# Block 1's residual load split into per-chunk DMAs spread between the last raw weight loads, with the residual semaphore thresholds re-based

A Trainium2 kernel in raw Bass, reviewed for correctness before it was run.

## The reference

~~~python
import numpy as np
import jax
import jax.numpy as jnp
def _softmax(x, axis=-1):
    return jax.nn.softmax(x, axis=axis)
def _gelu(x):
    return jax.nn.gelu(x, approximate=True)
def _silu(x):
    return jax.nn.silu(x)
def _sigmoid(x):
    return jax.nn.sigmoid(x)
def _layernorm(x, axis=-1, eps=1e-05):
    m = jnp.mean(x, axis=axis, keepdims=True)
    v = jnp.var(x, axis=axis, keepdims=True)
    return (x - m) / jnp.sqrt(v + eps)
def _scatter_add(tgt, idx, src, axis=0):
    return tgt.at[idx].add(src)
def _segment_sum(src, seg, n):
    return jax.ops.segment_sum(src, seg, n)
kernel_name = 'mk_recurrent_d1_jaxref_r8_9c4b99'
def setup_inputs(seed: int=0):
    np.random.seed(seed)
    _w = jnp.asarray
    def _L0_attn_setup():
        import jax, jax.numpy as jnp
        import numpy as np
        N_STATE = 64
        SEQ_L = 512
        BATCH, HCH = (16, 64)
        DT_MIN, DT_MAX = (0.001, 0.1)
        def _make_DPLR_HiPPO(N):
            P = np.sqrt(1 + 2 * np.arange(N))
            A = P[:, None] * P[None, :]
            A = np.tril(A) - np.diag(np.arange(N))
            nhippo = -A
            p = 0.5 * np.sqrt(2 * np.arange(1, N + 1) + 1.0)
            q = 2 * p
            S = nhippo + p[:, None] * q[None, :]
            Lambda, V = np.linalg.eig(S)
            Vc = V.conj().T
            p_t = Vc @ p
            q_t = Vc @ q.conj()
            return (Lambda, p_t, q_t, Vc)
        def _ri(z):
            return np.stack([z.real, z.imag], axis=-1).astype(np.float32)
        def _cplx(x_ri):
            return x_ri[..., 0] + 1j * x_ri[..., 1]
        def _s4_kernel(Lambda, p, q, B, Ct, step, L):
            Omega = jnp.exp(-2j * jnp.pi * (jnp.arange(L) / L))
            g = 2.0 / step * ((1.0 - Omega) / (1.0 + Omega))
            c = 2.0 / (1.0 + Omega)
            denom = g[:, None] - Lambda[None, :]
            cauchy = lambda v: (v[None, :] / denom).sum(-1)
            k00 = cauchy(Ct.conj() * B)
            k01 = cauchy(Ct.conj() * p)
            k10 = cauchy(q.conj() * B)
            k11 = cauchy(q.conj() * p)
            at_roots = c * (k00 - k01 * (1.0 / (1.0 + k11)) * k10)
            return jnp.fft.ifft(at_roots, L).real
        key = jax.random.key(seed)
        k_u, k_ct, k_b, k_d, k_ls = jax.random.split(key, 5)
        Lambda, p, q, Vc = _make_DPLR_HiPPO(N_STATE)
        u = jax.random.normal(k_u, (BATCH, HCH, SEQ_L), dtype=jnp.float32)
        Ct_ri = jax.random.normal(k_ct, (1, N_STATE, 2), dtype=jnp.float32) / np.sqrt(N_STATE)
        Bp = jax.random.normal(k_b, (N_STATE, 1), dtype=jnp.float32) / np.sqrt(N_STATE)
        D = jax.random.uniform(k_d, (1,), dtype=jnp.float32)
        log_step = jax.random.uniform(k_ls, (1,), dtype=jnp.float32, minval=np.log(DT_MIN), maxval=np.log(DT_MAX))
        return {'u': u, 'Lambda_ri': jnp.asarray(_ri(Lambda)), 'p_ri': jnp.asarray(_ri(p)), 'q_ri': jnp.asarray(_ri(q)), 'Vc_ri': jnp.asarray(_ri(Vc)), 'Ct_ri': Ct_ri, 'Bp': Bp, 'D': D, 'log_step': log_step}
    _L0_attn_in = _L0_attn_setup()
    def _L0_ffn_setup():
        import jax, jax.numpy as jnp
        import numpy as np
        DIM = 512
        HID = 1376
        R = 16
        SCALING = 32.0 / 16.0
        def _lora_linear(x, w, a, b):
            base = jnp.einsum('bsd,od->bso', x, w)
            low = jnp.einsum('bsr,or->bso', jnp.einsum('bsd,rd->bsr', x, a), b)
            return base + low * SCALING
        key = jax.random.key(seed)
        ks = jax.random.split(key, 10)
        s_in = 1.0 / np.sqrt(DIM)
        s_hid = 1.0 / np.sqrt(HID)
        return {'x': jax.random.normal(ks[0], (4, 256, DIM), jnp.float32), 'w1': jax.random.normal(ks[1], (HID, DIM), jnp.float32) * s_in, 'w3': jax.random.normal(ks[2], (HID, DIM), jnp.float32) * s_in, 'w2': jax.random.normal(ks[3], (DIM, HID), jnp.float32) * s_hid, 'lora_A1': jax.random.normal(ks[4], (R, DIM), jnp.float32) * s_in, 'lora_B1': jax.random.normal(ks[5], (HID, R), jnp.float32) * 0.02, 'lora_A3': jax.random.normal(ks[6], (R, DIM), jnp.float32) * s_in, 'lora_B3': jax.random.normal(ks[7], (HID, R), jnp.float32) * 0.02, 'lora_A2': jax.random.normal(ks[8], (R, HID), jnp.float32) * s_hid, 'lora_B2': jax.random.normal(ks[9], (DIM, R), jnp.float32) * 0.02}
    _L0_ffn_in = _L0_ffn_setup()
    _d = {'L0_attn_u': _L0_attn_in['u'], 'L0_attn_Lambda_ri': _L0_attn_in['Lambda_ri'], 'L0_attn_p_ri': _L0_attn_in['p_ri'], 'L0_attn_q_ri': _L0_attn_in['q_ri'], 'L0_attn_Vc_ri': _L0_attn_in['Vc_ri'], 'L0_attn_Ct_ri': _L0_attn_in['Ct_ri'], 'L0_attn_Bp': _L0_attn_in['Bp'], 'L0_attn_D': _L0_attn_in['D'], 'L0_attn_log_step': _L0_attn_in['log_step'], 'L0_ffn_w1': _L0_ffn_in['w1'], 'L0_ffn_w3': _L0_ffn_in['w3'], 'L0_ffn_w2': _L0_ffn_in['w2'], 'L0_ffn_lora_A1': _L0_ffn_in['lora_A1'], 'L0_ffn_lora_B1': _L0_ffn_in['lora_B1'], 'L0_ffn_lora_A3': _L0_ffn_in['lora_A3'], 'L0_ffn_lora_B3': _L0_ffn_in['lora_B3'], 'L0_ffn_lora_A2': _L0_ffn_in['lora_A2'], 'L0_ffn_lora_B2': _L0_ffn_in['lora_B2']}
    _x0 = _d['L0_attn_u']
    _d['L0_attn_u'] = jax.random.normal(jax.random.fold_in(jax.random.key(seed), 1), (2, 1024, 512), dtype=_x0.dtype)
    del _x0
    return _d
def reference(L0_attn_u, L0_attn_Lambda_ri, L0_attn_p_ri, L0_attn_q_ri, L0_attn_Vc_ri, L0_attn_Ct_ri, L0_attn_Bp, L0_attn_D, L0_attn_log_step, L0_ffn_w1, L0_ffn_w3, L0_ffn_w2, L0_ffn_lora_A1, L0_ffn_lora_B1, L0_ffn_lora_A3, L0_ffn_lora_B3, L0_ffn_lora_A2, L0_ffn_lora_B2):
    def _L0_attn_ref(u, Lambda_ri, p_ri, q_ri, Vc_ri, Ct_ri, Bp, D, log_step):
        import jax, jax.numpy as jnp
        import numpy as np
        N_STATE = 64
        SEQ_L = 512
        BATCH, HCH = (16, 64)
        DT_MIN, DT_MAX = (0.001, 0.1)
        def _make_DPLR_HiPPO(N):
            P = np.sqrt(1 + 2 * np.arange(N))
            A = P[:, None] * P[None, :]
            A = np.tril(A) - np.diag(np.arange(N))
            nhippo = -A
            p = 0.5 * np.sqrt(2 * np.arange(1, N + 1) + 1.0)
            q = 2 * p
            S = nhippo + p[:, None] * q[None, :]
            Lambda, V = np.linalg.eig(S)
            Vc = V.conj().T
            p_t = Vc @ p
            q_t = Vc @ q.conj()
            return (Lambda, p_t, q_t, Vc)
        def _ri(z):
            return np.stack([z.real, z.imag], axis=-1).astype(np.float32)
        def _cplx(x_ri):
            return x_ri[..., 0] + 1j * x_ri[..., 1]
        def _s4_kernel(Lambda, p, q, B, Ct, step, L):
            Omega = jnp.exp(-2j * jnp.pi * (jnp.arange(L) / L))
            g = 2.0 / step * ((1.0 - Omega) / (1.0 + Omega))
            c = 2.0 / (1.0 + Omega)
            denom = g[:, None] - Lambda[None, :]
            cauchy = lambda v: (v[None, :] / denom).sum(-1)
            k00 = cauchy(Ct.conj() * B)
            k01 = cauchy(Ct.conj() * p)
            k10 = cauchy(q.conj() * B)
            k11 = cauchy(q.conj() * p)
            at_roots = c * (k00 - k01 * (1.0 / (1.0 + k11)) * k10)
            return jnp.fft.ifft(at_roots, L).real
        L = u.shape[-1]
        Lambda = _cplx(Lambda_ri)
        p = _cplx(p_ri)
        q = _cplx(q_ri)
        Vc = _cplx(Vc_ri)
        Ct = _cplx(Ct_ri).reshape(-1)
        B = (Vc @ Bp.astype(Vc.dtype)).reshape(-1)
        step = jnp.exp(log_step)[0]
        K = _s4_kernel(Lambda, p, q, B, Ct, step, L).astype(u.dtype)
        n = 2 * L
        y = jnp.fft.irfft(jnp.fft.rfft(u, n=n) * jnp.fft.rfft(K, n=n), n=n)[..., :L]
        return y + D[0] * u
    def _L0_ffn_ref(x, w1, w3, w2, lora_A1, lora_B1, lora_A3, lora_B3, lora_A2, lora_B2):
        import jax, jax.numpy as jnp
        import numpy as np
        DIM = 512
        HID = 1376
        R = 16
        SCALING = 32.0 / 16.0
        def _lora_linear(x, w, a, b):
            base = jnp.einsum('bsd,od->bso', x, w)
            low = jnp.einsum('bsr,or->bso', jnp.einsum('bsd,rd->bsr', x, a), b)
            return base + low * SCALING
        h1 = _lora_linear(x, w1, lora_A1, lora_B1)
        h3 = _lora_linear(x, w3, lora_A3, lora_B3)
        g = jax.nn.silu(h1) * h3
        return _lora_linear(g, w2, lora_A2, lora_B2)
    x = L0_attn_u
    xn = _layernorm(x, axis=-1)
    s = _L0_attn_ref(xn, L0_attn_Lambda_ri, L0_attn_p_ri, L0_attn_q_ri, L0_attn_Vc_ri, L0_attn_Ct_ri, L0_attn_Bp, L0_attn_D, L0_attn_log_step)
    g = _silu(_L0_ffn_ref(xn, L0_ffn_w1, L0_ffn_w3, L0_ffn_w2, L0_ffn_lora_A1, L0_ffn_lora_B1, L0_ffn_lora_A3, L0_ffn_lora_B3, L0_ffn_lora_A2, L0_ffn_lora_B2))
    x = x + s * g
    return x
_drawn_inputs = setup_inputs
def setup_inputs(seed=0):
    import zlib
    import numpy as np
    out = dict(_drawn_inputs(seed))
    spreads = {}
    factors = {'L0_attn_Lambda_ri': 8.0,
     'L0_attn_p_ri': 8.0,
     'L0_attn_q_ri': 8.0,
     'L0_attn_Vc_ri': 8.0,
     'L0_attn_Ct_ri': 8.0,
     'L0_attn_Bp': 8.0,
     'L0_ffn_lora_A1': 3.743,
     'L0_ffn_lora_B1': 3.766,
     'L0_ffn_lora_A3': 2.892,
     'L0_ffn_lora_B3': 2.887,
     'L0_ffn_lora_A2': 2.92,
     'L0_ffn_lora_B2': 2.964}
    for name, (base, spread) in spreads.items():
        noise = np.random.default_rng([zlib.crc32(name.encode()), seed]).standard_normal(out[name].shape)
        drawn = base * np.exp(spread * noise) if base else spread * noise
        out[name] = jnp.asarray(drawn.astype(out[name].dtype))
    for name, factor in factors.items():
        out[name] = (out[name] * factor).astype(out[name].dtype)
    return out
~~~

## The kernel before

This version passed the check below.

Parts that the change does not touch are left out, as marked.

~~~python
from contextlib import ExitStack
import numpy as np
import concourse.bass as bass
from concourse import mybir
ALU = mybir.AluOpType
ACT = mybir.ActivationFunctionType
AXIS = mybir.AxisListType
F32 = mybir.dt.float32
F32R = mybir.dt.float32r
P = 128
D = 512
HID = 1376
R = 16
LORA_SCALE = 2.0
ROWS = 2048
NS = 64
BLK = 512
NBLK = ROWS // BLK
RT = BLK // P
DC = D // P
HT = (HID + P - 1) // P
EPS = 1e-5
COS, MASK, SIGN, MINUS_HALF, EULER, MINUS_ONE, EPSILON, EYE = 0, 8, 10, 11, 13, 14, 18, 20
MINUS_LOG_STEP, TWO_OVER_STEP, MINUS_RE, MINUS_IM = 0, 1, 2, 3
def hs(j):
    return min(P, HID - j * P)
PAIRED_FROM = 3
# ... lines 28 to 41 left out
LINE = 256
def tile_units(t0):
    return -(-group(t0)[1] * 4 // LINE) * LINE // 4
JOINT = HT - 2
LAST = HID - (HT - 1) * P
APART = P // 2
SHARED = LAST - APART
JOINT_COLS = 2 * group(JOINT)[1]
JOINT_HI = {1: 0, 3: P + LAST}
JOINT_GATE, JOINT_LAST, JOINT_UP = (0, 2 * P + 2 * P), (P, 3 * P + 2 * P), (2 * P, 4 * P + 2 * P)
JOINT_APART = 3 * P
# ... lines 53 to 67 left out
PART_AT = [sum(part_cols(u) for u in range(t)) for t in range(HT)]
EARLY_TILES, EARLY_UNITS = 2, slice(2 * P, 5 * P)
WIDE = EARLY_UNITS.stop - EARLY_UNITS.start
REST = HID - EARLY_UNITS.stop
EARLY_ST, EARLY_MV = 2 * D + EARLY_TILES * P, D + 2 * WIDE
LATE_ST, LATE_MV = HID - EARLY_TILES * P, 2 * REST
EARLY_COLS = EARLY_ST + EARLY_MV
LORA_COLS = EARLY_COLS + LATE_ST + LATE_MV
STACK_PARTS = ((0, EARLY_ST), (EARLY_ST, EARLY_COLS), (EARLY_COLS, EARLY_COLS + LATE_ST), (EARLY_COLS + LATE_ST, LORA_COLS))
# ... lines 77 to 87 left out
FIRST_COLS = {1: 2 * D, 3: 2 * D + 2 * P}
LORA_FIRST = 2 * D + 4 * P
LANES_EARLY, LANES = EARLY_COLS * R // P, LORA_COLS * R // P
STACK = ((1, 0), (0, 1), (0, 0))
STACK_STEP = P // R
FACTORS_BY_DVE = 832
PLAIN = {1: 1, 3: 1, 2: -1}
A_FIRST = {1: 0, 3: D}
FOLD_FIRST = [(1, 0), (3, 0), (1, 1), (3, 1)]
# ... lines 97 to 106 left out
FOLDS = FOLD_FIRST + [f for j in range(HT) for p in ("gate", "up", "down") for f in folds(p, j)]
FOLD_NO = {f: n for n, f in enumerate(FOLDS)}
POOL_LO = [(1, 3), (3, 3), (3, 4)]
DVE_LO = [f for f in FOLDS if f not in POOL_LO]
NORM_AT_FIRST = {(HT - 1, "up"): (0,), (HT - 1, "down"): (1,), "out": (2, 3)}
SPLIT_AT_FIRST = {(HT - 1, "down"): (0,), "out": (1, 2, 3)}
NORM_AT = {(5, "down"): (0,), (6, "down"): (1,), (7, "down"): (2,), (8, "down"): (3,), "out": ()}
SPLIT_AT = {(6, "down"): (0,), (7, "down"): (1,), (8, "down"): (2,), (9, "down"): (3,), "out": ()}
MOMENTS_AT_FIRST = {(4, "down"): (0,), (5, "down"): (1,), (6, "down"): (2, 3)}
MOMENTS_AT = {(r, "down"): (r,) for r in range(RT)}
RECIPROCAL_AT = [(2, "down"), (3, "down")]
KAPPA_AT = (4, "down")
K_PRODUCTS_AT = {(7, "gate"): (0, 1, 2), (7, "up"): (3,)}
K_SUMS_AT = {(7, "up"): slice(0, 2), (8, "gate"): slice(2, 4)}
TOEPLITZ_AT, TOEPLITZ_LO_AT = (9, "down"), (10, "gate")
K_PARTS = D // P
# ... lines 123 to 130 left out
def spare_table():
    table, count = {}, [0, 0]
    for n, use in enumerate(spare_uses()):
        table[use] = (n % 2, count[n % 2])
        count[n % 2] += 1
# ... lines 136 to 138 left out
SPARE = spare_table()
# ... lines 140 to 144 left out
def s4_constants():
    L = D
# ... lines 147 to 155 left out
    powers = np.tile([-0.5, -0.5, np.e, -1.0, -1.0, -1.0, -1.0, EPS, EPS], (P, 1))
# ... lines 157 to 163 left out
def build(nc, x, xT, w1, w3, w2, lora, lora_early, lora_late, s4_lanes, s4_vc, s4_bp, s4_scalars, trig, lanes, dft, outT):
    ctx = ExitStack()
    with ctx:
# ... lines 167 to 177 left out
        xt_off = top[0]
        xt = put("xt", [P, 2, 2, DC, BLK], F32R, LINE)
        ghl = put("ghl", [P, 2, BLK], F32R, LINE)
        ups = put("ups", [LAST, BLK])
        tzs = put("tzs", [P, 2, D], F32R, LINE)
        lora_off = top[0]
        lst = put("lora_stack", [P, LORA_COLS], F32R)
        xn_off = top[0]
        xn = put("xn", [P, RT, D])
        g = put("g", [P, BLK])
        tz = put("tz", [P, D])
        lane_c = put("lane_c", [P, EYE + P])
# ... lines 190 to 205 left out
        assert base + top[0] <= nc.sbuf_usable_end
        xnt = at("normal_rows", [P, 2, 2, DC, BLK], xt_off)
        raw = at("raw", [P, 6, BLK], xt_off + 2 * DC * BLK * 4)
        coef_row = at("coef_row", [P, D], xt_off + (2 * DC + 6) * BLK * 4)
        lr = at("lora_first", [P, LORA_FIRST], W13_AT[1, 7])
        spread = at("lora_spread", [P, LANES], W13_AT[3, 3])
# ... lines 212 to 224 left out
        half_res = (xn_off - lora_off) // 4
        xres = at("xres", [P, half_res + DC * BLK], lora_off)
        gate = at("gate", [P, 2, BLK], lora_off + DC * BLK * 4)
        rows_next = at("rows_next", [P, 2, D], lora_off + (DC + 2) * BLK * 4)
        scale_rows = at("scale_rows", [P, 2, BLK], lora_off + (DC + 4) * BLK * 4)
        assert lora_off + (DC + 6) * BLK * 4 <= xn_off
        rows_tile = 9
        rows_1 = at("rows_1", [P, RT, D], W13_AT[1, rows_tile])
        k_row = nc.dram_tensor("k_row", [1, P + D], F32, kind="Internal")
        k_dram = nc.dram_tensor("k_scratch", [P, P + D], F32, kind="Internal")
        coef_dram = nc.dram_tensor("coef_scratch", [D], F32, kind="Internal")
        scales_dram = nc.dram_tensor("scales_scratch", [2, BLK], F32, kind="Internal")
        def bank(name):
            return ctx.enter_context(nc.psum_tensor(name, [P, BLK], F32))
# ... lines 239 to 242 left out
        OUT_ORDER, LAST_ORDER = (3, 2, 1, 0), (3, 0, 1, 2)
        HALVES = (slice(0, BLK // 2), slice(BLK // 2, BLK))
        last_halves = (conv[LAST_ORDER[3]], f[LAST_ORDER[0]])
        def sem(name):
            return ctx.enter_context(nc.semaphore(name))
# ... lines 248 to 253 left out
        s4_in, trig_in, bvec_in, dft_in = sem("s4_in"), sem("trig_in"), sem("bvec_in"), sem("dft_in")
        res0_in, res_in = sem("res0_in"), sem("res_in")
        scale_rows_in, tz_in = sem("scale_rows_in"), sem("tz_in")
        out_done, scales_stored, k_stored = sem("out_done"), sem("scales_stored"), sem("k_stored")
# ... lines 258 to 286 left out
            return [(joint[:, c0:c1, JOINT_LAST[1] + LAST:JOINT_LAST[1] + LAST + n], slice(0, n),
                     joint[:, c0:c1, JOINT_HI[3]:JOINT_HI[3] + n]),
                    (joint[:, c0:c1, JOINT_APART + APART:JOINT_APART + P], slice(n, n + APART),
                     joint[:, c0:c1, JOINT_APART:JOINT_APART + APART])]
        def w13_tile(kind, j, hl):
            t0 = group(j)[0]
            if t0 == JOINT:
                s = (JOINT_GATE if kind == 1 else JOINT_UP)[hl]
                return joint[:, :, s:s + P]
            n = DC * tile_units(t0)
            s = W13_AT[kind, t0] // 4 + hl * n
            u = (j - t0) * P
            return w13[:, s:s + n].rearrange("p (c u) -> p c u", c=DC)[:, :, u:u + P]
        def folded(kind, j, hl):
            if kind == 2:
                return w2f[0:hs(j), j, hl, :]
            t0, units = group(j)
            chunks = part_chunks(j)
            if t0 == JOINT:
                s = JOINT_HI[kind] if hl == 0 else JOINT_GATE[1]
                return joint[:, chunks[0]:chunks[-1] + 1, s:s + units]
            n = DC * tile_units(t0)
            s = W13_AT[kind, t0] // 4 + hl * n
            return w13[:, s:s + n].rearrange("p (c u) -> p c u", c=DC)[:, chunks[0]:chunks[-1] + 1, 0:units]
        def raw_slot(kind, j):
            return (kind - 1) * 2 + j % 2
        def raw_tile(kind, j):
            s = raw_slot(kind, j)
            if kind == 2:
                return raw[0:hs(j), s, :]
            return raw[:, s, 0:part_cols(j)].rearrange("p (c u) -> p c u", u=group(j)[1])
        def fold_cols(kind, j):
            return D if kind == 2 else part_cols(j)
        def wait_split(eng, kind, j):
            if (kind, j) in POOL_LO:
                eng.wait_ge(wlo_pool, POOL_LO.index((kind, j)) + 1)
            else:
                eng.wait_ge(wlo_done, DVE_LO.index((kind, j)) + 1)
        def resid(par, c):
            return xres[:, bass.ds(par * half_res + c * BLK, BLK)]
        def stack_rows(n, part):
            cols = slice(*STACK_PARTS[part])
            return lst[n:P:STACK_STEP, cols].bitcast(F32).rearrange("r (k c) -> r k c", k=P // R)
        def spread_part(hl, part):
            c0, c1 = STACK_PARTS[part]
            return spread_hl[:, hl, c0 * R // P:c1 * R // P].bitcast(F32)
        def gate_last(n):
            return gate[:, n, :] if n < 2 else rows_next[:, n - 2, :]
        def row_tile(b, r):
            if isinstance(b, int) and b < 2:
                return (xn, rows_1)[b][:, r, :]
            return rows_next[:, r % 2, :]
        def wait_residual(eng, b):
            if isinstance(b, int) and b == 0:
                eng.wait_ge(res0_in, 16)
            else:
                eng.wait_ge(res_in, 16 * b)
        def wait_group(eng, kind, j):
            for t in range(group(j)[0], group_end(j) + 1):
                wait_split(eng, kind, t)
        block = ctx.enter_context(nc.Block())
        @block.sync
        def _(sync):
            def load_rows(b, pair):
                src = x[bass.ds(b * BLK, BLK), :].rearrange("(p r) d -> p r d", r=RT)[:, 2 * pair:2 * pair + 2, :]
                if isinstance(b, int) and b < 2:
                    dst = rows_1[:, 2 * pair:2 * pair + 2, :]
                else:
                    sync.wait_ge(stats_done, b * RT + 2 * pair)
                    dst = rows_next[:, :, :]
                sync.dma_start(dst, src).then_inc(rows_in[pair], 16)
            def store_scales(b):
                sync.wait_ge(shift_ready, b * (RT // 2))
                sync.dma_start(scales_dram[:, :].rearrange("k (p r) -> p k r", r=RT), scales[:, :, :]) \
                    .then_inc(scales_stored, 16)
            def spread_scales(b):
                sync.wait_ge(scales_stored, 16 * b)
                row = bass.AP(tensor=scales_dram, offset=0, ap=[[0, P], [BLK, 2], [1, BLK]])
                sync.dma_start(scale_rows[:, :, :], row).then_inc(scale_rows_in, 16)
            def load_raw(kind, j):
                if j >= 2:
                    wait_split(sync, kind, j - 2)
                if kind == 2:
                    src = w2[j * P:j * P + hs(j), :]
                else:
                    src = (w1 if kind == 1 else w3)[:, PART_AT[j]:PART_AT[j] + part_cols(j)]
                s = raw_slot(kind, j)
                dst = raw[0:hs(j), s, :] if kind == 2 else raw[:, s, 0:part_cols(j)]
                sync.dma_start(dst, src).then_inc(raw_in[s], 16)
            def load_residual(b, par):
                dst = xres[:, bass.ds(par * half_res, DC * BLK)].rearrange("p (c r) -> p c r", c=DC)
                src = xT[:, :, bass.ds(b * BLK, BLK)]
                sync.dma_start(dst, src).then_inc(res0_in if isinstance(b, int) and b == 0 else res_in, 16)
            def store(b, par):
                for n, c in enumerate(OUT_ORDER):
                    sync.wait_ge(res_done, b * DC + n + 1)
                    sync.dma_start(outT[c * P:(c + 1) * P, bass.ds(b * BLK, BLK)], resid(par, c)).then_inc(out_done, 16)
            def load_tile(r):
                sync.dma_start(xn[:, r, :], x[r * P:(r + 1) * P, :]).then_inc(x_in[r], 16)
            load_tile(0)
            sync.wait_ge(factors_dve, 1)
            sync.wait_ge(factors_pool, 1)
            sync.dma_start(lr[0:P:STACK_STEP, :], lora).then_inc(lora_in, 16)
            sync.dma_start(lane_c[:, :], lanes).then_inc(const_in, 16)
            load_raw(1, 0)
            load_tile(3)
            load_raw(3, 0)
            sync.dma_start(spread[:, 0:LANES_EARLY], lora_early).then_inc(spread_in, 16)
            for kind, j in FOLD_FIRST[2:] + [(2, 0)]:
                load_raw(kind, j)
            sync.dma_start(lane_d[:, :], s4_lanes).then_inc(s4_in, 16)
            sync.dma_start(scal[:, :], s4_scalars.to_broadcast([P, 2])).then_inc(s4_in, 16)
            sync.dma_start(bp_sb[:, :], s4_bp.to_broadcast([P, NS])).then_inc(bvec_in, 16)
            sync.dma_start(vc_sb[:, :, :], s4_vc).then_inc(bvec_in, 16)
            sync.dma_start(spread[:, LANES_EARLY:LANES], lora_late).then_inc(late_in, 16)
            sync.wait_ge(spread_lo, 1)
            sync.wait_ge(stack_cleared, 2)
            for n, (st, _) in enumerate(STACK):
                sync.dma_start(stack_rows(n, 0), spread_part(st, 0)).then_inc(early_st_in, 16)
            early = [(1, 2), (3, 2), (1, 3), (2, 1), (3, 3)]
            for kind, j in early[:2]:
                load_raw(kind, j)
            sync.dma_start(trig_sb[:, :, :].rearrange("p a l -> p (a l)"), trig.to_broadcast([P, 2 * D])) \
                .then_inc(trig_in, 16)
            for kind, j in early[2:]:
                load_raw(kind, j)
            later = [f_ for f_ in FOLDS[len(FOLD_FIRST):] if f_ not in early + [(2, 0)]]
            for kind, j in later[:6]:
                load_raw(kind, j)
            load_rows(1, 0)
            load_rows(1, 1)
            for kind, j in later[6:14]:
                load_raw(kind, j)
            sync.dma_start(dft_sb[:, :, :], dft).then_inc(dft_in, 16)
            for kind, j in later[14:17]:
                load_raw(kind, j)
            sync.wait_ge(xt_turned, RT)
            load_residual(1, 1)
            for kind, j in later[17:]:
                load_raw(kind, j)
            store_scales(1)
            sync.wait_ge(fold_ready, len(FOLDS))
            spread_scales(1)
            load_residual(0, 0)
            store(0, 0)
            with sync.Fori(1, NBLK - 1) as b:
                load_rows(b + 1, 0)
                sync.wait_ge(out_done, b * (DC * 16))
                load_residual(b + 1, (b + 1) % 2)
                load_rows(b + 1, 1)
                store_scales(b + 1)
                spread_scales(b + 1)
                store(b, b % 2)
            b, par = NBLK - 1, (NBLK - 1) % 2
            parts = [(c, slice(0, BLK)) for c in LAST_ORDER[:3]] + [(LAST_ORDER[3], cols) for cols in HALVES]
            for i, (c, cols) in enumerate(parts):
                sync.wait_ge(res_done, b * DC + i + 1)
                sync.dma_start(outT[c * P:(c + 1) * P, b * BLK + cols.start:b * BLK + cols.stop], resid(par, c)[:, cols]) \
                    .then_inc(out_done, 16)
            sync.wait_ge(out_done, (NBLK * DC + 1) * 16)
        @block.scalar
        def _(act):
            def fold_hi(kind, j):
                act.wait_ge(fold_added, FOLD_NO[kind, j] + 1)
                if (kind, j) == (1, rows_tile):
                    act.wait_ge(stats_done, 2 * RT)
                nc.scalar.copy(folded(kind, j, 0), raw_tile(kind, j)).then_inc(whi_done, 1)
            def rows_hi(r):
                act.wait_ge(xt_turned, r + 1)
                nc.scalar.copy(xt[:, 0, 0, :, r * P:(r + 1) * P],
                               f[r][:, :].rearrange("p (c u) -> p c u", c=DC)).then_inc(xhi_done, 1)
            def next_hi(b, c, par):
                act.wait_ge(normed, (b - 1) * DC + c + 1)
                nc.scalar.copy(xt[:, par, 0, c, :], xnt[:, par, 1, c, :]).then_inc(xhi_done, 1)
            def hidden(b, j):
                t = b * HT + j
                act.wait_ge(h1_ready, t + 1)
                if not (isinstance(b, int) and t == 0):
                    act.wait_ge(glo_done, t)
                if j == HT - 1:
                    nc.scalar.activation(g[0:LAST, :], h1[0:LAST, :], ACT.Silu).then_inc(silu_done, 1)
                    if not isinstance(b, int) or b > 0:
                        act.wait_ge(g_done, b * HT)
                    nc.scalar.copy(ups[APART:LAST, :], h1[LAST:P, :]).then_inc(shared_moved, 1)
                    return
                nc.scalar.activation(g[:, :], h1[:, :], ACT.Silu).then_inc(silu_done, 1)
            def move_apart(b):
                act.wait_ge(h3_ready, b * HT + HT)
                nc.scalar.copy(ups[0:APART, :], h3[APART:P, :]).then_inc(apart_moved, 1)
            def hidden_hi(b, j):
                t = b * HT + j
                if j == HT - 1:
                    move_apart(b)
                act.wait_ge(g_done, t + 1)
                if j > 0:
                    act.wait_ge(g_used, b * (HT - 1) + j)
                elif not isinstance(b, int) or b > 0:
# ... lines 484 to 492 left out
            def last_gate(b):
                act.wait_ge(res_done, b * DC)
                for n, c in enumerate(LAST_ORDER):
                    act.wait_ge(f_ready, b * DC + n + 1)
                    nc.scalar.activation(gate_last(n), f[c][:, :], ACT.Silu).then_inc(gate_done, 1)
            def out_gate(b):
                for n, c in enumerate(OUT_ORDER):
                    e = b * DC + n
                    act.wait_ge(f_ready, e + 1)
# ... lines 502 to 504 left out
            def body(b, par_next, first, last):
                norm_at = NORM_AT_FIRST if first else NORM_AT
                for j in range(HT):
                    for place in ("gate", "up", "down"):
                        if place == "gate" and not (first and j == 0):
                            hidden(b, j)
                        if first:
# ... lines 512 to 515 left out
                        for c in () if last else norm_at.get((j, place), ()):
                            next_hi(b + 1, c, par_next)
                        if first and (j, place) == (1, "gate"):
                            act.wait_ge(trig_in, 16)
                            act.wait_ge(small_ready, 1)
                            for out, trig_row, n in ((den_re, 1, MINUS_RE), (den_im, 1, MINUS_IM), (res, 0, TWO_OVER_STEP)):
                                nc.scalar.activation(out[:, :], trig_sb[:, trig_row, :], ACT.Identity,
                                                     scale=small[:, n:n + 1]).then_inc(den_ready, 1)
                        if first and (j, place) == KAPPA_AT:
                            act.wait_ge(kappa_ready, 1)
                            nc.scalar.copy(kap[:, :, :], sp[SPARE[("kappa",)][0]][:, 0:32].rearrange("p (c k) -> p c k", c=4)) \
                                .then_inc(kappa_copied, 1)
                            act.wait_ge(kappa_copied, 1)
                            act.sem_inc(spare_free[SPARE[("kappa",)][0]], 1)
                        if first and (j, place) == TOEPLITZ_AT:
                            act.wait_ge(tz_in, 16)
                            nc.scalar.copy(tzs[:, 0, :], tz[:, :]).then_inc(tz_hi, 1)
# ... lines 533 to 563 left out
        def _(dve):
# ... lines 565 to 578 left out
            def fold_lo(kind, j):
                if (kind, j) in POOL_LO:
                    return
                dve.wait_ge(whi_done, FOLD_NO[kind, j] + 1)
                if kind == 3 and j >= JOINT:
                    for part, (low, units, high) in enumerate(joint_lows(j)):
                        ins = nc.vector.tensor_tensor(low, raw_tile(kind, j)[:, :, units], high.bitcast(F32), ALU.subtract)
                    ins.then_inc(wlo_done, 1)
# ... lines 587 to 589 left out
            def rows_moments(b, r):
                i = b * RT + r
                if isinstance(b, int) and b == 0:
                    dve.wait_ge(x_in[r], 16)
                else:
# ... lines 595 to 638 left out
            def last_sum(b, par):
                steps = [(n, conv[c], slice(0, BLK)) for n, c in enumerate(LAST_ORDER[:3])]
                steps += [(3, out, cols) for out, cols in zip(last_halves, HALVES)]
                wait_residual(dve, b)
                for i, (n, out, cols) in enumerate(steps):
                    part = gate_last(n)[:, cols]
                    dve.wait_ge(gate_done, b * DC + n + 1)
                    dve.wait_ge(conv_ready, b * DC + i + 1)
                    nc.vector.tensor_tensor(part, part, out[:, cols], ALU.mult).then_inc(conv_used, 1)
                    dve.wait_ge(conv_used, b * DC + i + 1)
                    sum_ = resid(par, LAST_ORDER[n])[:, cols]
                    nc.vector.tensor_tensor(sum_, sum_, part, ALU.add).then_inc(res_done, 1)
            def out_sum(b, par):
                for n, c in enumerate(OUT_ORDER):
                    e = b * DC + n
                    dve.wait_ge(gate_done, e + 1)
# ... lines 655 to 660 left out
                    wait_residual(dve, b)
                    nc.vector.tensor_tensor(resid(par, c), resid(par, c), gate[:, n % 2, :], ALU.add) \
                        .then_inc(res_done, 1)
            def body(b, par, par_next, first, last):
# ... lines 665 to 668 left out
                for j in range(HT):
                    for place in ("gate", "up", "down"):
                        if place == "up" and not (first and j == 0):
                            hidden_mul(b, j)
                        if first:
# ... lines 674 to 680 left out
                            late = now[-1:]
                        if first and (j, place) in K_SUMS_AT:
                            parts = K_SUMS_AT[j, place]
                            dve.wait_ge(k_products, parts.stop)
                            nc.vector.tensor_reduce(kcol[:, parts], dft_sb[:, parts, :], AXIS.X, ALU.add).then_inc(k_summed, 1)
                        if first and (j, place) in K_PRODUCTS_AT:
                            dve.wait_ge(dft_in, 16)
                            dve.wait_ge(coef_row_in, 16)
# ... lines 689 to 691 left out
                        if place == "up":
                            hidden_lo(b, j)
                        if first and (j, place) in RECIPROCAL_AT:
                            n = RECIPROCAL_AT.index((j, place))
                            dve.wait_ge(mag_ready, 1)
# ... lines 697 to 702 left out
                        for r in () if last else moments_at.get((j, place), ()):
                            rows_moments(b + 1, r)
                        if first and (j, place) == TOEPLITZ_LO_AT:
                            dve.wait_ge(tz_hi, 1)
                            nc.vector.tensor_tensor(tzs[:, 1, :], tz[:, :], tzs[:, 0, :].bitcast(F32), ALU.subtract) \
# ... lines 708 to 742 left out
        def _(pe):
# ... lines 744 to 748 left out
            def fold(kind, j):
# ... lines 750 to 760 left out
                else:
                    t0, units = group(j)
                    for n, c in enumerate(part_chunks(j)):
                        a, bc = (A_FIRST[kind] + c * P, FIRST_COLS[kind] + t0 * P) if plain else (a_col(kind, c), b_col(kind, t0))
                        mm = pe.matmul(bankt[:, n * units:(n + 1) * units], fac[:, a:a + P], fac[:, bc:bc + units],
# ... lines 766 to 772 left out
            def three(out, w, m, start, stop):
                pe.matmul(out, w[1], m[0], start=start, stop=False)
                pe.matmul(out, w[0], m[1], start=False, stop=False)
                return pe.matmul(out, w[0], m[0], start=False, stop=stop)
            def hidden(b, par, j, kind, out, rows=slice(0, BLK)):
                for c in range(DC):
                    if j == 0 and kind == 1 and not (isinstance(b, int) and b == 0):
                        pe.wait_ge(xlo_done, b * DC + c + 1)
                    mm = three(out[:, rows], [w13_tile(kind, j, hl)[:, c, :] for hl in (0, 1)],
# ... lines 782 to 788 left out
            def hidden_apart(b, par):
                for c in range(DC):
                    for hl in (1, 0):
                        mm = pe.matmul(h3[:, :], joint[:, c, JOINT_APART:JOINT_APART + P], xt[:, par, hl, c, :],
                                       start=(c == 0 and hl == 1), stop=(c == DC - 1 and hl == 0))
                mm.then_inc(h3_ready, 1)
            def keep_busy(n):
                for _ in range(n):
                    pe.matmul(h1[:, 0:P], g[:, 0:P], g[:, 0:P], start=True, stop=True)
            def start():
                lo, hi = slice(0, BLK // 2), slice(BLK // 2, BLK)
                pe.wait_ge(g_cleared, 1)
                keep_busy(11)
# ... lines 802 to 825 left out
            def down_wait(b, j):
                t = b * HT + j
                pe.wait_ge(ghi_done, t + 1)
                pe.wait_ge(glo_done, t + 1)
                if j == 0 and (not isinstance(b, int) or b > 0):
                    pe.wait_ge(gate_done, b * DC)
            def down_chunk(j, c):
# ... lines 833 to 873 left out
            def body(b, par, first, last):
# ... lines 875 to 902 left out
                    if j > 0:
                        if first:
                            wait_split(pe, 2, j - 1)
                        down(b, j - 1)
                    if first:
                        extras(j, "down")
                if first:
                    pe.wait_ge(tz_lo, 1)
                    wait_split(pe, 2, HT - 1)
                    pe.wait_ge(pads_cleared, 1)
                if last:
                    convolve(b, par, LAST_ORDER[0], first)
                    down_wait(b, HT - 1)
                    for c in LAST_ORDER:
                        down_chunk(HT - 1, c).then_inc(f_ready, 1)
                    for c in LAST_ORDER[1:3]:
                        convolve(b, par, c, first)
                    convolve_halves(b, par, LAST_ORDER[3])
                    return
                for n, c in enumerate(OUT_ORDER):
                    if n < DC - 1:
                        convolve(b, par, c, first)
                    if n == 0:
                        down_wait(b, HT - 1)
                    down_chunk(HT - 1, c).then_inc(f_ready, 1)
                    if n == DC - 1:
                        convolve(b, par, c, first)
            body(0, 0, True, False)
            with pe.Fori(1, NBLK - 1) as b:
                body(b, b % 2, False, False)
            body(NBLK - 1, (NBLK - 1) % 2, False, True)
        @block.gpsimd
        def _(pool):
            steps = [0]
            def then(ins):
                steps[0] += 1
                ins.then_inc(s4_step, 1)
                pool.wait_ge(s4_step, steps[0])
            def ts(out, a, scalar, op):
                return nc.gpsimd.tensor_scalar(out, a, scalar, None, op)
            def tt(out, a, c, op):
                return nc.gpsimd.tensor_tensor(out, a, c, op)
            def rows_rstd(b, r):
                two, n = slice(r, r + 2), (b - 1) * (RT // 2) + r // 2 + 1
                pool.wait_ge(moments_ready, b * RT + r + 2)
                tt(scales[:, 0, two], moments[:, two, 1], lane_c[:, EPSILON:EPSILON + 2], ALU.add).then_inc(eps_added, 1)
                pool.wait_ge(eps_added, n)
                tt(scales[:, 0, two], scales[:, 0, two], lane_c[:, MINUS_HALF:MINUS_HALF + 2], ALU.pow) \
                    .then_inc(rstd_ready, 1)
                pool.wait_ge(rstd_ready, n)
                tt(scales[:, 1, two], moments[:, two, 0], scales[:, 0, two], ALU.mult).then_inc(shift_step, 1)
                pool.wait_ge(shift_step, n)
                tt(scales[:, 1, two], scales[:, 1, two], lane_c[:, MINUS_ONE:MINUS_ONE + 2], ALU.mult) \
                    .then_inc(shift_ready, 1)
            def next_scale(b, par):
                pool.wait_ge(scale_rows_in, 16 * b)
                pool.wait_ge(res_in, 16 * b)
                for c in range(DC):
                    tt(xnt[:, par, 1, c, :], resid(par, c), scale_rows[:, 0, :], ALU.mult).then_inc(scaled, 1)
            nc.gpsimd.memset(g[:, 0:P], 0.0).then_inc(g_cleared, 1)
            pool.wait_ge(g_cleared, 1)
            nc.gpsimd.memset(lr[:, FACTORS_BY_DVE:LORA_FIRST], 0.0).then_inc(factors_pool, 1)
            pool.wait_ge(factors_pool, 1)
            nc.gpsimd.memset(lst[:, EARLY_COLS:LORA_COLS].bitcast(F32), 0.0).then_inc(stack_cleared, 1)
            nc.gpsimd.memset(half[:, :], -0.5).then_inc(half_set, 1)
            pool.wait_ge(half_set, 1)
            for r in range(RT):
                pool.wait_ge(first_eps, r + 1)
                tt(scales[:, 0, r:r + 1], scales[:, 0, r:r + 1], half[:, :], ALU.pow).then_inc(first_rstd, 1)
                pool.wait_ge(first_rstd, r + 1)
                nc.gpsimd.tensor_scalar(scales[:, 1, r:r + 1], moments[:, r, 0:1], scales[:, 0, r:r + 1], -1.0,
                                        ALU.mult, ALU.mult).then_inc(first_shift, 1)
                pool.wait_ge(first_shift, r + 1)
            pool.wait_ge(const_in, 16)
            def fold_lo(kind, j):
                pool.wait_ge(whi_done, FOLD_NO[kind, j] + 1)
                tt(folded(kind, j, 1), raw_tile(kind, j), folded(kind, j, 0).bitcast(F32), ALU.subtract) \
                    .then_inc(wlo_pool, 1)
                pool.wait_ge(wlo_pool, POOL_LO.index((kind, j)) + 1)
            pool.wait_ge(spread_lo, 1)
            pool.wait_ge(stack_cleared, 2)
            for n, (_, mv) in enumerate(STACK):
                pool.dma_start(stack_rows(n, 1), spread_part(mv, 1)).then_inc(early_mv_in, 16)
            pool.wait_ge(s4_in, 16 * 2)
            then(ts(small[:, MINUS_LOG_STEP:MINUS_LOG_STEP + 1], scal[:, 1:2], -1.0, ALU.mult))
            then(tt(small[:, TWO_OVER_STEP:TWO_OVER_STEP + 1], lane_c[:, EULER:EULER + 1],
                    small[:, MINUS_LOG_STEP:MINUS_LOG_STEP + 1], ALU.pow))
            then(ts(small[:, TWO_OVER_STEP:TWO_OVER_STEP + 1], small[:, TWO_OVER_STEP:TWO_OVER_STEP + 1], 2.0, ALU.mult))
            then(ts(small[:, MINUS_RE:MINUS_IM + 1], lane_d[:, 0:2], -1.0, ALU.mult))
            pool.sem_inc(small_ready, 1)
            pool.wait_ge(spread_lo, 2)
            for n, (st, mv) in enumerate(STACK):
                pool.dma_start(stack_rows(n, 2), spread_part(st, 2)).then_inc(late_stack_in, 16)
                pool.dma_start(stack_rows(n, 3), spread_part(mv, 3)).then_inc(late_stack_in, 16)
            then(ts(vtmp[:, 0:1], lane_d[:, 3:4], lane_c[:, SIGN:SIGN + 1], ALU.mult))
            then(ts(vtmp[:, 1:2], lane_d[:, 5:6], lane_c[:, SIGN:SIGN + 1], ALU.mult))
            pool.wait_ge(bvec_in, 32)
            for c in range(2):
                then(tt(bprod[:, c, :], vc_sb[:, c, :], bp_sb[:, :], ALU.mult))
            n = NS // 2
            while n > 1:
                then(tt(bprod[:, :, 0:n], bprod[:, :, 0:n], bprod[:, :, n:2 * n], ALU.add))
                n //= 2
            then(tt(bvec[:, :], bprod[:, :, 0], bprod[:, :, 1], ALU.add))
            pool.wait_ge(den_ready, 3)
            then(tt(den_im[:, :], den_im[:, :], res[:, :], ALU.add))
            then(tt(mag[:, :], den_re[:, :], den_re[:, :], ALU.mult))
            then(tt(res[:, :], den_im[:, :], den_im[:, :], ALU.mult))
            tt(mag[:, :], mag[:, :], res[:, :], ALU.add).then_inc(mag_ready, 1)
            for kind, j in POOL_LO:
                fold_lo(kind, j)
            v = vmat[:, :].rearrange("p (k r) -> p k r", r=2)
            for ui, (ua, ub) in enumerate([(lane_d[:, 4:5], vtmp[:, 1:2]), (lane_d[:, 2:3], vtmp[:, 0:1])]):
                for wi, (wre, wim) in enumerate([(bvec[:, 0:1], bvec[:, 1:2]), (lane_d[:, 6:7], lane_d[:, 7:8])]):
                    k = 2 * ui + wi
                    then(tt(vtmp[:, 4:5], ua, wre, ALU.mult))
# ... lines 1019 to 1088 left out
def kernel(L0_attn_u, L0_attn_Lambda_ri, L0_attn_p_ri, L0_attn_q_ri, L0_attn_Vc_ri, L0_attn_Ct_ri, L0_attn_Bp,
# ... lines 1090 to 1120 left out
    arrays = {
        "x": c(x), "xT": c(x.T.reshape(DC, P, ROWS).transpose(1, 0, 2)),
        "w1": c(turned_tiles(L0_ffn_w1)), "w3": c(turned_tiles(_np.asarray(L0_ffn_w3)[up])), "w2": c(_np.asarray(L0_ffn_w2).T),
        "lora": _np.concatenate([a1, a3, b1.T[:, :2 * P], b3.T[:, :2 * P]], axis=1),
# ... lines 1125 to 1131 left out
    args = [nc.dram_tensor(f"{k}_dram", a.shape, _mybir.dt.from_np(a.dtype), kind="ExternalInput").ap()
            for k, a in arrays.items()]
    args.append(nc.dram_tensor("outT_dram", (D, ROWS), F32, kind="ExternalOutput").ap())
# ... lines 1135 to 1138 left out
~~~

## The change

The residual rows of block 1 used to arrive in one large DMA that sat on the sync queue ahead of the last raw weight tiles. The change cuts that transfer into one DMA per 128-feature chunk and issues the pieces between the remaining `load_raw` calls, so that weight tiles are not held up behind 1 MiB of residual. Since block 1 now raises `res_in` once per chunk, every wait on that semaphore is raised by `16 * (DC - 1)`. Blocks 2 and 3 still load their residual with one DMA each inside the loop.

~~~diff
--- before.py
+++ after.py
@@ -339,9 +339,9 @@
         def wait_residual(eng, b):
             if isinstance(b, int) and b == 0:
                 eng.wait_ge(res0_in, 16)
             else:
-                eng.wait_ge(res_in, 16 * b)
+                eng.wait_ge(res_in, 16 * b + 16 * (DC - 1))
         def wait_group(eng, kind, j):
             for t in range(group(j)[0], group_end(j) + 1):
                 wait_split(eng, kind, t)
         block = ctx.enter_context(nc.Block())
@@ -376,8 +376,10 @@
             def load_residual(b, par):
                 dst = xres[:, bass.ds(par * half_res, DC * BLK)].rearrange("p (c r) -> p c r", c=DC)
                 src = xT[:, :, bass.ds(b * BLK, BLK)]
                 sync.dma_start(dst, src).then_inc(res0_in if isinstance(b, int) and b == 0 else res_in, 16)
+            def load_residual_part(c):
+                sync.dma_start(resid(1, c), xT[:, c, BLK:2 * BLK]).then_inc(res_in, 16)
             def store(b, par):
                 for n, c in enumerate(OUT_ORDER):
                     sync.wait_ge(res_done, b * DC + n + 1)
                     sync.dma_start(outT[c * P:(c + 1) * P, bass.ds(b * BLK, BLK)], resid(par, c)).then_inc(out_done, 16)
@@ -420,11 +422,12 @@
             sync.dma_start(dft_sb[:, :, :], dft).then_inc(dft_in, 16)
             for kind, j in later[14:17]:
                 load_raw(kind, j)
             sync.wait_ge(xt_turned, RT)
-            load_residual(1, 1)
-            for kind, j in later[17:]:
+            for n, (kind, j) in enumerate(later[17:]):
                 load_raw(kind, j)
+                if n % 2 == 0 and n < 2 * DC:
+                    load_residual_part(n // 2)
             store_scales(1)
             sync.wait_ge(fold_ready, len(FOLDS))
             spread_scales(1)
             load_residual(0, 0)
@@ -955,9 +958,9 @@
                 tt(scales[:, 1, two], scales[:, 1, two], lane_c[:, MINUS_ONE:MINUS_ONE + 2], ALU.mult) \
                     .then_inc(shift_ready, 1)
             def next_scale(b, par):
                 pool.wait_ge(scale_rows_in, 16 * b)
-                pool.wait_ge(res_in, 16 * b)
+                pool.wait_ge(res_in, 16 * b + 16 * (DC - 1))
                 for c in range(DC):
                     tt(xnt[:, par, 1, c, :], resid(par, c), scale_rows[:, 0, :], ALU.mult).then_inc(scaled, 1)
             nc.gpsimd.memset(g[:, 0:P], 0.0).then_inc(g_cleared, 1)
             pool.wait_ge(g_cleared, 1)
~~~

## The check

The check is the build for the chip, then a run in the instruction-level simulator with its race detector on. The run must end, and the outputs must be finite and agree with the reference within bounds. The ways it can end:

A. it passes
B. a data race: two accesses to the same memory (SBUF, PSUM or DRAM) that nothing orders, a PSUM bank conflict among them
C. a semaphore race: a wait that different increments can meet, or an increment or clear that is not ordered with a wait and can change what the wait sees
D. deadlock or hang: instructions wait on each other for ever, whether the build finds the cycle, the simulator stops, or the run times out
E. NaN or inf turns up in an output or on the way
F. wrong values: finite, but they differ from the reference by more than the check allows
G. a read of memory that was never written or still holds another tile's data, or an access out of bounds
H. the build refuses the kernel: no space, an operand or instruction that the hardware rules do not allow, or a check of the builder such as low-precision accumulation
I. the chip stops the program with an error

## The review, before the run

**Increments of `res_in` against its waits.** This is the riskiest place. The new waits are `16 * b + 16 * (DC - 1)`. With `DC = 4` that is 64 for block 1, 80 for block 2 and 96 for block 3. Block 1 must therefore issue exactly four part DMAs of 16 each. The Trainium skill's page on DMA says a completed DMA contributes 16, so three parts can never give more than 48.

The parts come from `for n, (kind, j) in enumerate(later[17:])` under `if n % 2 == 0 and n < 2 * DC`. Four parts need n = 0, 2, 4 and 6, so `later[17:]` must hold at least seven entries.

**Length of `later`.** `HT = (1376 + 127) // 128 = 11`. Each of the three kinds has one fold per tile:
- `PART_AT` has one entry per tile in `range(HT)`.
- `w2f` is indexed per j.
- `wait_group` and `wait_split(pe, 2, ...)` need every (kind, j) in `FOLDS`.
- `FOLD_NO` treats the entries as unique.

The definition of `folds` is not shown, but these uses leave 33 entries. Removing the four of `FOLD_FIRST` leaves 29. Removing the five of `early` and `(2, 0)` leaves 23. The earlier slices take 6 + 8 + 3 = 17, so `later[17:]` has six entries, n = 0..5. Parts are issued for n = 0, 2, 4, that is c = 0, 1, 2. Chunk 3 is never loaded, and the guard `n < 2 * DC` never binds. `res_in` stands at 48 when the prologue ends.

**Can a later increment rescue the wait?** The next increment is `load_residual(b + 1, ...)` for block 2, inside `sync.Fori`. Before it stands `store(0, 0)`, which waits `res_done >= 1`.
- `res_done` for block 0 comes from DVE's `out_sum`, which waits `gate_done`.
- `gate_done` comes from ACT's `out_gate(0)`, which follows the whole tile loop.
- In that loop `NORM_AT_FIRST` places `next_hi(1, 0, ...)` at `(HT - 1, "up")`, which waits `normed >= 1`.
- `normed` for block 1 must follow GpSimd's `next_scale`, the producer of `xnt[:, par, 1, c, :]`. That waits `res_in >= 64` before its first multiply.

The cycle is GpSimd on sync, sync on DVE, DVE on ACT, and ACT on the normalised rows that GpSimd starts. Nothing else raises `res_in`; block 0 uses `res0_in`. All engines stop near the end of block 0.

**Memory reuse.** `resid(1, c)` starts at `half_res`, which is `xn_off`, so it overwrites `xn` (`RT * D = DC * BLK` columns, the same size). `sync.wait_ge(xt_turned, RT)` still precedes all the part loads. Later issue only adds slack, so there is no new write-after-read hazard.

**Readers.** `next_scale` and `wait_residual` both ask for the total, so no partial count lets a reader in early. If all four parts existed, the thresholds 64, 80 and 96 would match 64 + 16 + 16. Several part DMAs sharing one semaphore is safe when the wait is for the full sum. Block 2's DMA cannot fill block 1's count, because sync is stopped before issuing it.

**Shapes.** `resid(1, c)` is `[P, 512]` and `xT[:, c, BLK:2 * BLK]` is `[P, 512]`, both F32. The layout matches the old `p (c r) -> p c r` destination.

**Block 0.** `res0_in` and `load_residual(0, 0)` are unchanged.

**Raw loads.** Their order and slot waits are unchanged. The part DMAs carry no wait of their own, so `fold_ready` still reaches `len(FOLDS)`.

**PSUM and numerics.** Neither is touched. If execution could continue, chunk 3 would hold old normalised rows, but the wait stops it first.

The place that deserves the least trust is the loop over `later[17:]`, whose length decides how many chunks are loaded.

Chances: A 6%, B 2%, C 3%, D 85%, E 0%, F 2%, G 1%, H 1%, I 0%.

Forecast: D

## The result

The version deadlocked.

~~~text
DeadlockException: Deadlock detected!
simulate(): machine quiescent with 23 timeline(s) still parked — deadlock:
  core 0 I-1162: parked on SemWait { wait: SyncWait { sync_type: semaphore, id: 146, ant_name: Some("scaled"), wait_mode: sem_ge_imm, wait_value: Some(1), wait_reg: None }, receive_overhead_ns: 7 }
  core 0 I-1164: parked on DeviceAcquire { device: Engine { engine: DVE, component: WAIT_STAGE }, role: OTHER, parts: DeviceParts { mask: 65535, mode: 0 } }
  core 0 I-1166: parked on DeviceAcquire { device: Engine { engine: DVE, component: WAIT_STAGE }, role: OTHER, parts: DeviceParts { mask: 65535, mode: 0 } }
  core 0 I-1168: parked on DeviceAcquire { device: Engine { engine: DVE, component: WAIT_STAGE }, role: OTHER, parts: DeviceParts { mask: 65535, mode: 0 } }
  core 0 I-1170: parked on DeviceAcquire { device: Engine { engine: DVE, component: WAIT_STAGE }, role: OTHER, parts: DeviceParts { mask: 65535, mode: 0 } }
  core 0 I-1172: parked on DeviceAcquire { device: Engine { engine: DVE, component: WAIT_STAGE }, role: OTHER, parts: DeviceParts { mask: 65535, mode: 0 } }
  core 0 I-1174: parked on DeviceAcquire { device: Engine { engine: DVE, component: WAIT_STAGE }, role: OTHER, parts: DeviceParts { mask: 65535, mode: 0 } }
  core 0 I-1176: parked on DeviceAcquire { device: Engine { engine: DVE, component: WAIT_STAGE }, role: OTHER, parts: DeviceParts { mask: 65535, mode: 0 } }
  core 0 I-1178: parked on DeviceAcquire { device: Engine { engine: DVE, component: WAIT_STAGE }, role: OTHER, parts: DeviceParts { mask: 65535, mode: 0 } }
  core 0 I-191: parked on SemWait { wait: SyncWait { sync_type: semaphore, id: 175, ant_name: Some("res_done"), wait_mode: sem_ge_imm, wait_value: Some(1), wait_reg: None }, receive_overhead_ns: 0 }
  core 0 I-3525: parked on SemWait { wait: SyncWait { sync_type: semaphore, id: 125, ant_name: Some("res_in"), wait_mode: sem_ge_imm, wait_value: Some(64), wait_reg: None }, receive_overhead_ns: 35 }
  core 0 I-3526: parked on DeviceAcquire { device: Engine { engine: Pool, component: WAIT_STAGE }, role: OTHER, parts: DeviceParts { mask: 65535, mode: 0 } }
  core 0 I-3527: parked on DeviceAcquire { device: Engine { engine: Pool, component: WAIT_STAGE }, role: OTHER, parts: DeviceParts { mask: 65535, mode: 0 } }
  core 0 I-3528: parked on DeviceAcquire { device: Engine { engine: Pool, component: WAIT_STAGE }, role: OTHER, parts: DeviceParts { mask: 65535, mode: 0 } }
  core 0 I-3530: parked on DeviceAcquire { device: Engine { engine: Pool, component: WAIT_STAGE }, role: OTHER, parts: DeviceParts { mask: 65535, mode: 0 } }
[cut]
~~~

## The repair

A later version passed the same check. Against the failing version:

~~~diff
--- before.py
+++ after.py
@@ -419,20 +419,20 @@
             load_rows(1, 1)
             for kind, j in later[6:14]:
                 load_raw(kind, j)
             sync.dma_start(dft_sb[:, :, :], dft).then_inc(dft_in, 16)
             for kind, j in later[14:17]:
                 load_raw(kind, j)
             sync.wait_ge(xt_turned, RT)
             for n, (kind, j) in enumerate(later[17:]):
                 load_raw(kind, j)
-                if n % 2 == 0 and n < 2 * DC:
-                    load_residual_part(n // 2)
+                if n < DC:
+                    load_residual_part(n)
             store_scales(1)
             sync.wait_ge(fold_ready, len(FOLDS))
             spread_scales(1)
             load_residual(0, 0)
             store(0, 0)
             with sync.Fori(1, NBLK - 1) as b:
                 load_rows(b + 1, 0)
                 sync.wait_ge(out_done, b * (DC * 16))
                 load_residual(b + 1, (b + 1) % 2)
~~~

## Why

The new waits need four increments of 16 on `res_in` before block 1's residual counts as loaded. `next_scale` waits `pool.wait_ge(res_in, 16 * b + 16 * (DC - 1))`, which for b = 1 and `DC` = 4 is 16 + 48 = 64. The four were to come from `load_residual_part`, called under `if n % 2 == 0 and n < 2 * DC:` inside `for n, (kind, j) in enumerate(later[17:]):`. Chunks 0, 1, 2 and 3 need n = 0, 2, 4 and 6, so the slice must hold seven entries.

It holds six, counted as follows. With one fold per kind and tile, three kinds times `HT` = 11 give 33. Four are in `FOLD_FIRST`, five in `early`, and `(2, 0)` is excluded by name, which leaves 23. The first 17 are used before the loop. So n runs from 0 to 5, parts go out at n = 0, 2 and 4, and `res_in` ends at 48.

The order of events follows from the code:

- Sync leaves the loop and runs `store_scales(1)`, `spread_scales(1)` and `load_residual(0, 0)`. The last raises `res0_in`, not `res_in`. Sync then enters `store(0, 0)`, whose first wait is `res_done` >= 1. The next `res_in` increment is the `load_residual(b + 1, ...)` in the `Fori`, behind that wait. The message has I-191 parked on `res_done` with value 1.
- GpSimd is in `next_scale` for block 1. It has passed its `scale_rows_in` wait and stands at `res_in` >= 64, ahead of the first multiply that raises `scaled`. The message has I-3525 parked on `res_in` with value 64, a value that only b = 1 produces, and Pool instructions queued at `WAIT_STAGE`.
- DVE is parked on `scaled` with value 1 (I-1162), with eight more DVE instructions behind it. `res_done` is raised by DVE in `out_sum` and has not reached 1, so block 0's first sum lies beyond that wait in DVE's in-order stream.

So GpSimd waits for an increment that sync has yet to issue, sync waits for DVE's first sum, and DVE waits for GpSimd's first multiply.

The repair has two changed lines, `if n < DC:` and `load_residual_part(n)`, and both matter. The first issues a part after each of the first four raw loads of this loop, n = 0 to 3, and the second makes n itself the chunk index. Four entries are enough, `res_in` reaches 64, and all four chunks of `resid(1, c)` are written. The thresholds stay as they were. This cures the fault: the missing data is now loaded. Lowering the thresholds to 48 would have let the readers in with chunk 3 never fetched (not run).

The two runs also bound the slice. Since only the issue condition and the chunk index changed, at least four entries exist and fewer than seven, which agrees with six. The body of `folds`, the place where GpSimd calls `next_scale`, and DVE's lines around the `scaled` wait are not printed. The message does not give the value of `res_in`, and it is cut before all 23 timelines appear, so what ACT and PE waited on is not settled.

## On a chip

The same hang would be expected on a chip, because the fourth increment is never issued before the engines block on each other, whatever the timing. This rests on the code and on the Trainium skill's page on debugging hangs, which gives an unsatisfiable set of semaphore waits as one cause of a kernel hang; no chip run is shown.

## The review in hindsight

The forecast was right, and the deciding step was the count: "so `later[17:]` has six entries, n = 0..5. Parts are issued for n = 0, 2, 4". It turned the slice into a number, set it against the seven entries that the `n % 2` guard needs, and arrived at 48 against 64. The message confirms the wait of 64 on `res_in` and shows a wait of 1 on `res_done`, the value that sync's `store(0, 0)` asks for first.

Asking "Can a later increment rescue the wait?" separated a hang from a read that block 2's DMA would have let through too early.

The review's cycle is longer than the one in the message, though none of its steps is shown to be wrong. The review closed it through ACT, by way of `gate_done`, `next_hi` and `normed`. The message shows DVE itself parked on `scaled` with value 1, so the printed cycle closes without ACT. Whether ACT was also held does not appear in the printed part. The DVE lines with that wait are left out of the listing, so the shorter path could not be read there, and the verdict did not depend on it.

## What to carry to other kernels

When one DMA is split into pieces issued from inside another loop, count the trips that satisfy the issue condition and multiply by the increment, then compare with the raised threshold. A bound such as `n < 2 * DC` does not supply trips that the list does not have, so work out the list's length from its slices. If the count falls short, look in program order for the next increment of the same semaphore and ask whether its engine can reach it before the waiter is released; if it can, the wait passes without the missing piece, which is a fault too.
